# A change to a kernel

A Trainium2 kernel in raw Bass for eight cores. Each change is traced through the code before it is run; then its result is given, and at the end why.

## The inputs

From the reference program:

~~~python
kernel_name = 'mk_recurrent_d1_jaxref_2048_3e6a37'
~~~

The reference program's inputs, by name, type and shape, before any split over the cores:

~~~text
L0_attn_x: float32 [8, 2048, 2048]
L0_attn_Wq: float32 [2048, 4096]
L0_attn_Wk: float32 [2048, 1024]
L0_attn_Wv: float32 [2048, 512]
L0_attn_Wo: float32 [2048, 2048]
L0_attn_lq1: float32 [16, 128]
L0_attn_lq2: float32 [16, 128]
L0_attn_lk1: float32 [16, 128]
L0_attn_lk2: float32 [16, 128]
L0_attn_rms_w: float32 [128]
L0_ffn_w_up: float32 [4096, 2048]
L0_ffn_w_down: float32 [2048, 4096]
~~~

## The kernel

This version passes the check below. Parts that the changes do not touch are left out, as marked.

~~~python
import itertools
import numpy as np
import ml_dtypes
import concourse.bass as bass
import concourse.mybir as mybir
from concourse.bass_utils import run_bass_kernel_spmd
from concourse.alu_op_type import AluOpType as AO
from contextlib import ExitStack
F32 = mybir.dt.float32
BF16 = mybir.dt.bfloat16
I8 = mybir.dt.int8
W8 = mybir.dt.float8e4
# ... lines 13 to 67 left out
def build_program():
# ... lines 69 to 101 left out
    with ExitStack() as st:
        sbuf = lambda n, sh, ty: st.enter_context(nc.sbuf_tensor(n, sh, ty))
        sem = lambda n: st.enter_context(nc.semaphore(n))
# ... lines 105 to 115 left out
        h128f_s = sbuf("h128f_s", [128, 128], F32)
# ... lines 117 to 121 left out
        ones_s = sbuf("ones_s", [128, 128], F32)
# ... lines 123 to 134 left out
def _lambda(nc, sem, dve, g):
    loaded, mul, mm, ex, sub, rep = (sem("l_" + n) for n in
                                     ("ld", "mul", "mm", "ex", "sub", "rep"))
    with ExitStack() as ph:
        sb = lambda n, sh: ph.enter_context(nc.sbuf_tensor(n, sh, F32))
        pt = lambda n: ph.enter_context(nc.psum_tensor(n, [128, 512], F32))
# ... lines 141 to 143 left out
        loads = [(g["tri_s"], g["trid"]), (g["h128b_s"], g["h128bd"]),
                 (g["h128f_s"], g["h128fd"]), (g["idn_s"], g["idnd"]),
                 (g["onr"], g["ones_rd"]), (g["onc"], g["ones_cd"]),
                 (g["rms_s"], g["rmswd"]), (g["eps1_s"], g["eps1d"]),
                 (g["ones_s"], g["onesd"]), (g["epsidn_s"], g["epsidnd"]),
                 (g["idf_s"], g["idfd"]), (g["nh128b_s"], g["nh128bd"])] + list(zip(l, g["lqk"]))
        with nc.Block() as blk:
# ... lines 151 to 174 left out
            def _(e):
# ... lines 176 to 179 left out
                e.copy(out=g["neglam"][:, :], in_=p2[:, 0:16]).then_inc(rep, 1)
def _front(nc, sem, dve, g):
    ld = [sem(f"n_ld{i}") for i in range(3)]
    var, sdv, ngd, xnd, tp, xe = (sem("n_" + n) for n in ("var", "sd", "ng", "xn", "tp", "xe"))
    mm, ev, bf, mxd, mt, dgd, rep, qd, cvd = (
        sem("h_" + n) for n in ("mm", "ev", "bf", "mx", "mt", "dg", "rep", "q", "cv"))
# ... lines 186 to 191 left out
    with ExitStack() as ph:
        sb = lambda n, sh, ty=F32: ph.enter_context(nc.sbuf_tensor(n, sh, ty))
        two = lambda n, sh, ty=F32: [sb(f"{n}{i}", sh, ty) for i in range(2)]
        pt = lambda n, sh, ty=F32: ph.enter_context(nc.psum_tensor(n, sh, ty))
        xt = [sb(f"xt{i}", [128, 2048]) for i in range(3)]
        bst, mv, sd, rstd, negmr = (two(n, [128, k]) for n, k in
                                    (("bst", 24), ("mv", 2), ("sd", 1), ("rstd", 1), ("negmr", 1)))
        xnb, xnT = two("xnb", [128, 2048], BF16), two("xnT", [128, 16, 512], BF16)
        W = two("nW", [128, 16, 512])
        mx, diag, rm1 = sb("nmx", [128, 512]), sb("ndiag", [128, 512]), sb("rm1", [128, 4])
        qi, qbf = sb("nqi", [128, 16, 512], I8), two("nqbf", [128, 16, 512], BF16)
# ... lines 203 to 207 left out
        psH = [pt(f"psNH{i}", [128, 512]) for i in range(4)]
        psX, psR = pt("psNX", [128, 512]), pt("psNR", [128, 512])
        with nc.Block() as blk:
# ... lines 211 to 255 left out
            def _(e):
# ... lines 257 to 268 left out
                def hadamard(c):
                    e.wait_ge(xe, 8 * c + 8)
                    for k in range(8):
                        for a in range(2):
                            n = 16 * c + 2 * k + a
                            if n >= 4:
                                e.wait_ge(bf if a else ev, (n - 4) // 2 + 1)
                            for b in range(8):
                                h = g["nh128b_s"] if bin(k & b).count("1") % 2 else g["h128b_s"]
                                op = e.matmul(psH[n % 4][:, :], h[:, :], xnT[c % 2][:, 8 * a + b, :],
                                              start=(b == 0), stop=(b == 7))
                            op.then_inc(mm, 1)
                def scale(c):
                    e.wait_ge(mxd, c + 1)
                    for i in range(4):
                        op = e.transpose(psX[:, i * 128:(i + 1) * 128], mx[:, i * 128:(i + 1) * 128],
# ... lines 285 to 287 left out
                    if c:
                        e.wait_ge(qd, c)
                    e.matmul(psR[:, :], g["ones_s"][:, :], diag[:, :], start=True,
# ... lines 291 to 293 left out
                for c in range(4):
                    hadamard(c)
# ... lines 296 to 298 left out
                for k in range(2):
                    e.wait_ge(col, k + 1)
                    e.matmul(psH[k][0:1, 0:1], g["onc"][:, :], cols[k][:, :],
                             start=True, stop=True).then_inc(wmm, 1)
                for k in range(2):
                    e.wait_ge(rt, k + 1)
                    e.matmul(psH[2 + k][:, 0:1], g["onr"][:, :], rtmp[k][:, :],
                             start=True, stop=True).then_inc(wmm, 1)
                e.wait_ge(rt, 3)
                e.matmul(psX[:, 0:1], g["onr"][:, :], g["combo"][:, :],
                         start=True, stop=True).then_inc(wmm, 1)
            @blk.scalar
            def _(e):
                def evacuate(t):
# ... lines 313 to 316 left out
                    for i in range(2):
                        e.wait_ge(tp, 2 * t + i + 1)
                        e.copy(out=xnT[c % 2][:, 8 * i:8 * i + 8, (t % 4) * 128:(t % 4 + 1) * 128],
# ... lines 320 to 334 left out
                def half(c):
                    if c >= 2:
                        e.wait_ge(qd, c - 1)
                    for k in range(8):
                        e.wait_ge(mm, 16 * c + 2 * k + 1)
                        e.copy(out=W[c % 2][:, k, :], in_=psH[2 * k % 4][:, :]).then_inc(ev, 1)
                def widen(c):
                    e.wait_ge(qd, c + 1)
                    if c >= 2:
                        e.wait_ge(qst[c % 2], 64 * (c // 2))
                    for q in range(4):
                        e.copy(out=qbf[c % 2][:, 4 * q:4 * q + 4, :],
# ... lines 347 to 356 left out
                for k, src in enumerate((psH[2], psH[3], psX)):
                    e.wait_ge(wmm, 3 + k)
                    e.copy(out=rws[k][:, :], in_=src[:, 0:1]).then_inc(wrep, 1)
            @blk.vector
            def _(e):
# ... lines 362 to 388 left out
                def last_stage(c):
                    Wc = W[c % 2]
                    for k in range(8):
                        n = 16 * c + 2 * k + 1
                        e.wait_ge(mm, n + 1)
                        e.wait_ge(ev, 8 * c + k + 1)
                        dve(e, e.tensor_tensor(Wc[:, 8 + k, :], Wc[:, k, :], psH[n % 4][:, :],
                                               AO.subtract))
                        op = e.tensor_tensor(Wc[:, k, :], Wc[:, k, :], psH[n % 4][:, :], AO.add)
# ... lines 398 to 406 left out
                def quantise(c):
                    m1 = g["m1c"][:, 4 * c:4 * c + 4]
                    e.wait_ge(mt, c + 1)
                    dve(e, e.tensor_reduce(m1, psX[:, :].rearrange("p (i c) -> p i c", i=4),
# ... lines 411 to 415 left out
                    for i in range(4):
                        op = e.tensor_scalar(diag[:, i * 128:(i + 1) * 128], g["idf_s"][:, :],
# ... lines 418 to 423 left out
                    for q in range(4):
                        op = e.tensor_tensor(qi[:, 4 * q:4 * q + 4, :], W[c % 2][:, 4 * q:4 * q + 4, :],
                                             psR[:, :].unsqueeze(1).broadcast_to([128, 4, 512]), AO.mult)
                    op.then_inc(qd, 1)
# ... lines 428 to 439 left out
                for k in range(2):
                    e.wait_ge(wmm, k + 1)
                    dve(e, e.tensor_scalar(ws[k][:, :], psH[k][0:1, 0:1], 1.0 / NW_ELEM, 1e-5,
# ... lines 443 to 448 left out
def _project(nc, sem, dve, g):
    tab, mm, ev, vtp, vcp, rope = (
        sem("p_" + n) for n in ("tab", "mm", "ev", "vtp", "vcp", "rope"))
# ... lines 452 to 460 left out
    with ExitStack() as ph:
        sb = lambda n, sh, ty=F32: ph.enter_context(nc.sbuf_tensor(n, sh, ty))
# ... lines 463 to 475 left out
        w8i = [sb(f"w8i{i}", [128, 2, 512], I8) for i in range(2)]
# ... lines 477 to 500 left out
        with nc.Block() as blk:
# ... lines 502 to 578 left out
            def _(e):
                nv = 0
                for gr, tc, kind, h, c, n, r in order():
# ... lines 582 to 586 left out
                    if n >= 4:
                        e.wait_ge(ev, ev_total(n - 3))
# ... lines 589 to 595 left out
                    if kind == "v":
                        e.wait_ge(ev, n + 1)
# ... lines 598 to 604 left out
            def _(e):
# ... lines 606 to 612 left out
                for gr, tc, kind, h, c, n, r in order():
# ... lines 614 to 617 left out
                    if kind == "v":
                        if nv:
                            e.wait_ge(vtp, nv)
                        e.copy(out=vbfb[:, :], in_=psP[n % 4][:, :]).then_inc(ev, 1)
                        for i in range(4):
# ... lines 623 to 625 left out
                            e.copy(out=vstg[i][:, :], in_=psV[i][:, 0:128]).then_inc(vcp, 1)
                            nv += 1
                    else:
# ... lines 629 to 631 left out
                        e.copy(out=Xc[b][:, :], in_=psP[n % 4][:, :])
                        e.copy(out=Xs[b][0:64, :], in_=psP[n % 4][64:128, :])
                        e.copy(out=Xs[b][64:128, :], in_=psP[n % 4][0:64, :]).then_inc(ev, 1)
            @blk.vector
            def _(e):
# ... lines 637 to 647 left out
                for gr, tc, kind, h, c, n, r in order():
# ... lines 649 to 655 left out
                    e.wait_ge(ev, n + 1)
# ... lines 657 to 661 left out
def _attention(nc, sem, dve, attT, g):
# ... lines 663 to 665 left out
    av, ar, sqd, ss, lnd, rsd, atd = (sem("a_" + n) for n in
                                      ("av", "ar", "sq", "ss", "ln", "rs", "at"))
    kT_h, qT_h, v_h, tri_s, idn_s = g["kT_h"], g["qT_h"], g["v_h"], g["tri_s"], g["idn_s"]
    NT, NM, SK = 256, 64, 2
    with ExitStack() as ph:
        sb = lambda n, sh, ty=F32: ph.enter_context(nc.sbuf_tensor(n, sh, ty))
        pt = lambda n, sh, ty=F32: ph.enter_context(nc.psum_tensor(n, sh, ty))
# ... lines 673 to 688 left out
        pieces, first = [], [0]
        for t in range(NT):
            qt = t % 16
            pieces.append([(b, min(8, qt + 1 - b)) for b in range(0, qt + 1, 8)])
            first.append(first[-1] + len(pieces[t]))
        with nc.Block() as blk:
            @blk.sync
            def _(e):
                for h in range(16):
# ... lines 698 to 706 left out
                    if h >= 2:
                        e.wait_ge(en[1], first[16 * (h - 1)])
# ... lines 709 to 711 left out
            def _(e):
                def energies(t):
# ... lines 714 to 719 left out
                    for i, (b, nb) in enumerate(pieces[t]):
                        n = first[t] + i
                        for c in range(2):
                            if n:
                                e.wait_ge(ex[c], n)
                            for b4 in range(0, nb, 4):
                                k = min(4, nb - b4)
                                col = c * T + (b + b4) * 128
                                diag = b + b4 + k == qt + 1
                                op = e.matmul(psE[c][:, b4 * 128:(b4 + k) * 128],
                                              qp[:, c * T + qt * 128:c * T + (qt + 1) * 128],
                                              kp[:, col:col + k * 128], start=True, stop=not diag)
                                if diag:
# ... lines 733 to 735 left out
                def turn(t):
                    for i, (b, nb) in enumerate(pieces[t]):
                        n = first[t] + i
# ... lines 739 to 746 left out
                def values(m, part):
                    gr, nk = m // 16, 4 * (m % 4) + 4
                    lo, hi = nk * part // 3, nk * (part + 1) // 3
                    if part == 0:
                        e.wait_ge(tv, first[4 * m + 4])
# ... lines 752 to 759 left out
                def sumsq(m):
# ... lines 761 to 764 left out
                    e.matmul(psSS[:, :], g["ones_s"][:, :], sqb[m % 2][:, :], start=True, stop=False)
                    e.matmul(psSS[:, :], g["ones_s"][:, :], dz[m % 2][:, :],
# ... lines 767 to 780 left out
            def _(e):
                def first_exp(t):
                    if t >= 4:
                        e.wait_ge(ysd, t - 3)
                    for i, (b, nb) in enumerate(pieces[t]):
                        n = first[t] + i
# ... lines 787 to 792 left out
                def second_exp(t):
                    ks, r = (t % 16 + 1) * 128, t % 4
                    e.wait_ge(dif, t + 1)
                    if t >= 2:
                        e.wait_ge(tp, first[t - 1])
# ... lines 798 to 822 left out
            def _(e):
                def combine(t):
                    h, ks, r = t // 16, (t % 16 + 1) * 128, t % 4
                    one, two, four = slice(r, r + 1), slice(2 * r, 2 * r + 2), 4 * r
                    e0, e1 = eb[0][t % 4], eb[1][t % 3]
                    e.wait_ge(ex[0], first[t + 1])
                    e.wait_ge(ex[1], first[t + 1])
                    z = Za[:, four:four + 2]
                    if len(pieces[t]) == 2:
                        dve(e, e.tensor_add(Zs[:, two], z, Za[:, four + 2:four + 4]))
                        z = Zs[:, two]
                    dve(e, e.reciprocal(R[:, two], z))
# ... lines 835 to 840 left out
                def evacuate(t):
                    m, q = t // 4, t % 4
                    for i, (b, nb) in enumerate(pieces[t]):
                        n = first[t] + i
# ... lines 845 to 873 left out
            def _(e):
                def diagonal(t):
                    qt = t % 16
                    e.wait_ge(ex[0], first[t + 1])
# ... lines 878 to 880 left out
                    m, q, r = t // 4, t % 4, t % 4
                    e.wait_ge(ysd, t + 1)
                    if m >= 2:
                        e.wait_ge(ss, m - 1)
                    e.tensor_scalar(dz[m % 2][:, q * 128:(q + 1) * 128], g["epsidn_s"][:, :],
                                    Z2[:, r:r + 1], Z2[:, r:r + 1],
                                    AO.mult, AO.mult).then_inc(dzd, 1)
                def squares(m):
                    e.wait_ge(ar, m + 1)
                    if m >= 2:
                        e.wait_ge(ss, m - 1)
                    e.tensor_tensor(sqb[m % 2][:, :], araw[m % 2][:, :], araw[m % 2][:, :],
                                    AO.mult).then_inc(sqd, 1)
                for s in range(NT + 14):
                    if s < NT:
                        diagonal(s)
                    if s >= SK + 1 and s - SK - 1 < NT:
                        eps_diagonal(s - SK - 1)
                    m, part = divmod(s - 9, 4)
                    if part == 0 and 0 <= m < NM:
                        squares(m)
def _wo(nc, sem, attT, g):
    mm, ev = sem("o_mm"), sem("o_ev")
    wl = [sem(f"o_wl{i}") for i in range(2)]
    sto = [sem(f"o_st{i}") for i in range(4)]
    wo, s_h = g["wo"], g["s_h"]
    with ExitStack() as ph:
        wos = [ph.enter_context(nc.sbuf_tensor(f"wos{i}", [128, 16, 512], BF16)) for i in range(2)]
        sstg = [ph.enter_context(nc.sbuf_tensor(f"sstg{i}", [128, 512], BF16)) for i in range(4)]
        psS = [ph.enter_context(nc.psum_tensor(f"psS{i}", [128, 512], F32)) for i in range(4)]
        with nc.Block() as blk:
            @blk.gpsimd
            def _(e):
                for ch in range(4):
                    if ch >= 2:
                        e.wait_ge(mm, 16 * (ch - 1))
                    for k in range(0, 16, 4):
                        e.dma_start(out=wos[ch % 2][:, k:k + 4, :],
                                    in_=wo[k * 128:(k + 4) * 128, ch * 512:(ch + 1) * 512]
                                    .rearrange("(k p) c -> p k c", p=128)).then_inc(wl[ch % 2], 16)
            @blk.tensor
            def _(e):
                for ch in range(4):
                    e.wait_ge(wl[ch % 2], 64 * (ch // 2 + 1))
                    for t in range(16):
                        n = 16 * ch + t
                        if n >= 4:
                            e.wait_ge(ev, n - 3)
                        for k in range(16):
                            op = e.matmul(psS[n % 4][:, :],
                                          attT[:, k * T + t * 128:k * T + (t + 1) * 128],
                                          wos[ch % 2][:, k, :], start=(k == 0), stop=(k == 15))
                        op.then_inc(mm, 1)
            @blk.scalar
            def _(e):
                for n in range(64):
                    e.wait_ge(mm, n + 1)
                    if n >= 4:
                        e.wait_ge(sto[n % 4], 16 * (n // 4))
                    e.copy(out=sstg[n % 4][:, :], in_=psS[n % 4][:, :]).then_inc(ev, 1)
            @blk.sync
            def _(e):
                for n in range(64):
                    ch, t = n // 16, n % 16
                    e.wait_ge(ev, n + 1)
                    e.dma_start(out=s_h[t * 128:(t + 1) * 128, ch * 512:(ch + 1) * 512],
                                in_=sstg[n % 4][:, :]).then_inc(sto[n % 4], 16)
                for i in range(4):
                    e.wait_ge(sto[i], 16 * 16)
def _ffn(nc, sem, dve, g):
    xl, rl, sq, mm, hm, ev, qd, cv = (sem("f_" + n) for n in
                                      ("xl", "rl", "sq", "mm", "hm", "ev", "q", "cv"))
    mxd, mt, dgd, rep, bet = (sem("f_" + n) for n in ("mx", "mt", "dg", "rep", "bet"))
    dm, sg, pm, pa = (sem("f_" + n) for n in ("dm", "sg", "pm", "pa"))
    ul = [sem(f"f_ul{i}") for i in range(3)]
    dl = [sem(f"f_dl{i}") for i in range(3)]
    xsl, osl = ([sem(f"f_{n}{i}") for i in range(2)] for n in ("xs", "os"))
    x, out, s_h, xq_h, wu8, wd8 = (g[n] for n in ("x", "out", "s_h", "xq_h", "wu8_h", "wd8_h"))
    NG = 32
    with ExitStack() as ph:
# ... lines 961 to 967 stand in the diff
        rb = [sb(f"rb{i}", [128, 512]) for i in range(2)]
        h2b = [sb(f"h2b{i}", [128, 512]) for i in range(2)]
        mx, diag = sb("fmx", [128, 512]), sb("fdiag", [128, 512])
        mxh = [sb(f"mxh{i}", [128, 512]) for i in range(2)]
        m2, rm2, least = (sb(n, [128, 4]) for n in ("m2", "rm2", "least"))
        beta = [sb(f"beta{i}", [128, 4]) for i in range(2)]
        gb = [sb(f"gb{i}", [128, 512]) for i in range(2)]
        sx = sb("fsx", [128, 4, 512], BF16)
        xo = [sb(f"fxo{i}", [128, 4, 512]) for i in range(2)]
        psU = [pt(f"psU{i}", [128, 512]) for i in range(2)]
        psH = [pt(f"psHf{i}", [128, 512]) for i in range(2)]
        psD = [pt(f"psD{i}", [128, 512]) for i in range(4)]
        psX, psR = psU[0], psH[1]
        plan, where, spare = [], list(range(8)), [8, 9]
        for r in range(8):
            pairs = {1: [(0, 1)], 3: [(2, 3), (0, 2), (1, 3)], 5: [(4, 5)],
                     7: [(6, 7), (4, 6), (5, 7), (0, 4), (1, 5), (2, 6), (3, 7)]}.get(r, [])
            plan.append((r, spare[0], []))
            for i, j in pairs:
                plan[-1][2].append((where[i], where[j], spare[0], spare[1]))
                where[i], where[j], spare[0], spare[1] = spare[0], spare[1], where[i], where[j]
        turns = sorted(range(8), key=lambda r: where[r])
        free_at = [max(1, sum(p <= q for p in where)) for q in range(8)]
        with nc.Block() as blk:
            @blk.sync
            def _(e):
                def up_weights(c, o):
                    n = NG * c + o
                    if n >= 3:
                        e.wait_ge(mm, n - 2)
                    e.dma_start(out=upw[n % 3][:, :, :], in_=wu8[:, o, :, :]).then_inc(ul[n % 3], 16)
                def up_first(c):
                    if c:
                        e.wait_ge(mm, NG * c)
                    for q in range(4):
                        e.dma_start(out=xq[:, 4 * q:4 * q + 4, :],
                                    in_=xq_h.rearrange("p (f t) -> p f t", f=16)[
                                        :, 4 * q:4 * q + 4, c * 512:(c + 1) * 512]).then_inc(xl, 16)
                    for o in range(3):
                        up_weights(c, o)
                def down_weights(c, j):
                    n = 16 * c + j
                    if n >= 3:
                        e.wait_ge(dm, 4 * (n - 2))
                    e.dma_start(out=dnw[n % 3][:, :, :],
                                in_=wd8[:, j // 4, (j % 4) * 8:(j % 4 + 1) * 8, :]
                                ).then_inc(dl[n % 3], 16)
                def rows(c, eh):
                    j = 4 * c + eh
                    if j:
                        e.wait_ge(pm, 4 * j)
                    if j >= 2:
                        e.wait_ge(osl[j % 2], 16 * (j // 2))
                    cols = slice(eh * 512, (eh + 1) * 512)
                    toks = slice(c * 512, (c + 1) * 512)
                    e.dma_start(out=sx[:, :, :], in_=s_h[toks, cols].rearrange(
                        "(i p) c -> p i c", p=128)).then_inc(xsl[j % 2], 16)
                    e.dma_start(out=xo[j % 2][:, :, :], in_=x[toks, cols].rearrange(
                        "(i p) c -> p i c", p=128)).then_inc(xsl[j % 2], 16)
                def store(c, eh):
                    j = 4 * c + eh
                    e.wait_ge(pa, 4 * (j + 1))
                    e.dma_start(out=out[c * 512:(c + 1) * 512, eh * 512:(eh + 1) * 512].rearrange(
                        "(i p) c -> p i c", p=128), in_=xo[j % 2][:, :, :]).then_inc(osl[j % 2], 16)
                def down_first(c):
                    for j in range(3):
                        down_weights(c, j)
                    rows(c, 0)
                def down_rest(c):
                    for j in range(3, 16):
                        down_weights(c, j)
                        if j % 4 == 3 and j > 3:
                            store(c, j // 4 - 1)
                            rows(c, j // 4)
                        if j == 12 and c < 2:
                            up_first(c + 2)
                    if c == 2:
                        down_first(3)
                    store(c, 3)
                up_first(0)
                for o in range(3, NG):
                    up_weights(0, o)
                up_first(1)
                for c in range(1, 4):
                    for o in range(3, NG):
                        up_weights(c, o)
                        if o == NG - 2:
                            down_first(c - 1)
                    down_rest(c - 1)
                down_rest(3)
                for i in range(2):
                    e.wait_ge(osl[i], 16 * 8)
            @blk.tensor
            def _(e):
                def hadamard(n):
                    e.wait_ge(sq, n + 1)
                    if n >= 2:
# ... lines 1065 to 1071 stand in the diff
                    for o in range(NG):
                        n = NG * c + o
                        e.wait_ge(ul[n % 3], 16 * (n // 3 + 1))
                        if n >= 2:
                            e.wait_ge(rl, n - 1)
                        for f in range(16):
# ... lines 1078 to 1084 stand in the diff
                    e.wait_ge(mxd, c + 1)
                    e.wait_ge(rl, NG * (c + 1))
                    for i in range(4):
                        op = e.transpose(psX[:, i * 128:(i + 1) * 128], mx[:, i * 128:(i + 1) * 128],
                                         g["idf_s"][:, :])
                    op.then_inc(mt, 1)
                def spread_scale(c):
                    e.wait_ge(dgd, c + 1)
                    e.wait_ge(ev, NG * (c + 1))
                    e.matmul(psR[:, :], g["ones_s"][:, :], diag[:, :], start=True,
                             stop=True).then_inc(rep, 1)
                def down(c, between):
                    for j in range(16):
                        eh, k8 = j // 4, j % 4
                        n = 16 * c + j
                        e.wait_ge(dl[n % 3], 16 * (n // 3 + 1))
                        if eh == 0:
                            e.wait_ge(cv, 8 * c + 2 * k8 + 2)
                        for i in range(4):
# ... lines 1104 to 1110 stand in the diff
                        if j == 11:
                            between[0]()
# ... lines 1113 to 1120 stand in the diff
                down(3, (lambda: None, lambda: None))
            @blk.scalar
            def _(e):
                def leave(n):
                    e.wait_ge(hm, n + 1)
                    if n % 4 == 0 and n >= NG:
                        e.wait_ge(qd, 8 * (n // NG - 1) + free_at[n % NG // 4])
                    e.copy(out=W[:, n % NG, :], in_=psH[n % 2][:, :]).then_inc(ev, 1)
                def convert(c, r):
# ... lines 1130 to 1136 stand in the diff
                        e.wait_ge(mm, n + 1)
# ... lines 1138 to 1151 stand in the diff
                        i = m % 4
                        e.wait_ge(dm, 16 * (m // 4) + 12 + i + 1)
                        if m % 16 == 0:
                            e.wait_ge(bet, c + 1)
                        if m >= 2:
                            e.wait_ge(pa, m - 1)
                        e.activation(gb[m % 2][:, :], psD[i][:, :], AF.Silu,
                                     scale=beta[c % 2][:, i:i + 1]).then_inc(sg, 1)
                for c in range(4):
                    up(c)
                    if c:
                        gate(c - 1)
                for r in range(8):
                    convert(3, r)
                gate(3)
            @blk.vector
            def _(e):
                def inner(r, by):
                    a, t = W[:, 4 * r:4 * r + 4, :], W[:, 4 * by:4 * by + 4, :]
                    pa_, pt_ = (v.rearrange("p (i two) c -> p i two c", two=2) for v in (a, t))
                    e.tensor_tensor(pt_[:, :, 0, :], pa_[:, :, 0, :], pa_[:, :, 1, :], AO.add)
                    dve(e, e.tensor_tensor(pt_[:, :, 1, :], pa_[:, :, 0, :], pa_[:, :, 1, :],
                                           AO.subtract))
                    e.tensor_tensor(a[:, 0:2, :], t[:, 0:2, :], t[:, 2:4, :], AO.add)
                    dve(e, e.tensor_tensor(a[:, 2:4, :], t[:, 0:2, :], t[:, 2:4, :], AO.subtract))
                def outer(i, j, k, l):
                    a, b, p, m = (W[:, 4 * q:4 * q + 4, :] for q in (i, j, k, l))
                    e.tensor_tensor(p, a, b, AO.add)
                    dve(e, e.tensor_tensor(m, a, b, AO.subtract))
                reg = [W[:, 4 * q:4 * q + 4, :] for q in where]
                for c in range(4):
                    for r, by, pairs in plan:
                        e.wait_ge(ev, NG * c + 4 * r + 4)
                        inner(r, by)
                        for quad in pairs:
                            outer(*quad)
                    for r in range(8):
                        op = e.tensor_reduce(W[:, 4 * spare[r // 4] + r % 4, :],
                                             reg[r].rearrange("p t c -> p c t"), axis=AX, op=AO.max,
                                             apply_absolute_value=True)
                    dve(e, op)
                    for k in range(2):
                        op = e.tensor_reduce(mxh[k][:, :], W[:, 4 * spare[k]:4 * spare[k] + 4, :]
                                             .rearrange("p t c -> p c t"), axis=AX, op=AO.max)
                    dve(e, op)
                    m1, thr = g["m1c"][:, 4 * c:4 * c + 4], least[:, :]
                    dve(e, e.reciprocal(thr, m1))
                    dve(e, e.tensor_scalar(thr, thr, g["rwsu"][:, :], None, AO.mult))
                    dve(e, e.scalar_tensor_tensor(thr, thr, 64e-5 * 127.0 ** 2 * 2048.0, thr,
                                                  AO.mult, AO.mult))
                    if c:
                        e.wait_ge(mt, c)
                    e.tensor_tensor(mx[:, :], mxh[0][:, :], mxh[1][:, :], AO.max).then_inc(mxd, 1)
                    e.wait_ge(mt, c + 1)
                    dve(e, e.tensor_reduce(m2[:, :], psX[:, :].rearrange("p (i c) -> p i c", i=4),
                                           axis=AX, op=AO.max))
                    dve(e, e.tensor_tensor(m2[:, :], m2[:, :], thr, AO.max))
                    dve(e, e.reciprocal(rm2[:, :], m2[:, :]))
                    if c:
                        e.wait_ge(rep, c)
                    for i in range(4):
                        op = e.tensor_scalar(diag[:, i * 128:(i + 1) * 128], g["idf_s"][:, :],
                                             rm2[:, i:i + 1], 127.0, AO.mult, AO.mult)
                    op.then_inc(dgd, 1)
                    bt = beta[c % 2][:, :]
                    if c >= 2:
                        e.wait_ge(sg, 16 * (c - 1))
                    dve(e, e.tensor_tensor(bt, m1, m1, AO.mult))
                    dve(e, e.tensor_tensor(bt, bt, m2[:, :], AO.mult))
                    e.tensor_scalar(bt, bt, g["combo_s"][:, :], None, AO.mult).then_inc(bet, 1)
                    e.wait_ge(rep, c + 1)
                    if c:
                        e.wait_ge(cv, 8 * c)
                    for r in turns:
                        e.tensor_tensor(K2i[:, 4 * r:4 * r + 4, :], reg[r],
                                        psR[:, :].unsqueeze(1).broadcast_to([128, 4, 512]),
                                        AO.mult).then_inc(qd, 1)
            @blk.gpsimd
            def _(e):
                for m in range(64):
                    j, i = m // 4, m % 4
                    e.wait_ge(sg, m + 1)
                    if i == 0:
                        e.wait_ge(xsl[j % 2], 32 * (j // 2 + 1))
                    e.tensor_tensor(gb[m % 2][:, :], gb[m % 2][:, :], sx[:, i, :],
                                    AO.mult).then_inc(pm, 1)
                    e.wait_ge(pm, m + 1)
                    e.tensor_tensor(xo[j % 2][:, i, :], gb[m % 2][:, :], xo[j % 2][:, i, :],
                                    AO.add).then_inc(pa, 1)
def _prep_inputs(L0_attn_x, L0_attn_Wq, L0_attn_Wk, L0_attn_Wv, L0_attn_Wo,
                 L0_attn_lq1, L0_attn_lq2, L0_attn_lk1, L0_attn_lk2,
                 L0_attn_rms_w, L0_ffn_w_up, L0_ffn_w_down):
    cons = _host_consts()
    f32 = np.float32
    wq = np.ascontiguousarray(np.asarray(L0_attn_Wq, dtype=f32)[:, _perm_cols(H)])
    wk = np.ascontiguousarray(np.asarray(L0_attn_Wk, dtype=f32)[:, _perm_cols(KVH)])
    wv = np.ascontiguousarray(np.asarray(L0_attn_Wv, dtype=f32))
    wo = np.ascontiguousarray(np.asarray(L0_attn_Wo, dtype=f32))
    wupT = np.ascontiguousarray(np.asarray(L0_ffn_w_up, dtype=f32).T)
    wdnT = np.ascontiguousarray(np.asarray(L0_ffn_w_down, dtype=f32).T)
    base = {
        "wq": wq, "wk": wk, "wv": wv, "wo": wo, "wupT": wupT, "wdnT": wdnT,
        "lq1": np.ascontiguousarray(np.asarray(L0_attn_lq1, dtype=f32).T),
        "lq2": np.ascontiguousarray(np.asarray(L0_attn_lq2, dtype=f32).T),
        "lk1": np.ascontiguousarray(np.asarray(L0_attn_lk1, dtype=f32).T),
        "lk2": np.ascontiguousarray(np.asarray(L0_attn_lk2, dtype=f32).T),
        "rmsw": np.ascontiguousarray(np.asarray(L0_attn_rms_w, dtype=f32).reshape(128, 1)),
        "c_lo": cons["c_lo"], "s_lo": cons["s_lo"],
        "c_hi": cons["c_hi"], "s_hi": cons["s_hi"],
        "trid": cons["tri"], "h128bd": cons["h128b"], "nh128bd": cons["nh128b"], "h128fd": cons["h128f"],
        "idnd": cons["idn"], "ones_rd": cons["ones_r"], "ones_cd": cons["ones_c"],
        "eps1d": np.full((128, 1), 1e-5, dtype=f32),
        "onesd": cons["ones"], "epsidnd": cons["epsidn"],
        "idfd": np.eye(128, dtype=f32),
    }
    xs = np.asarray(L0_attn_x, dtype=f32)
    in_maps = []
    for b in range(8):
        m = dict(base)
        m["x"] = np.ascontiguousarray(xs[b])
        in_maps.append(m)
    return in_maps
def kernel(L0_attn_x, L0_attn_Wq, L0_attn_Wk, L0_attn_Wv, L0_attn_Wo,
           L0_attn_lq1, L0_attn_lq2, L0_attn_lk1, L0_attn_lk2,
           L0_attn_rms_w, L0_ffn_w_up, L0_ffn_w_down):
    in_maps = _prep_inputs(L0_attn_x, L0_attn_Wq, L0_attn_Wk, L0_attn_Wv, L0_attn_Wo,
                           L0_attn_lq1, L0_attn_lq2, L0_attn_lk1, L0_attn_lk2,
                           L0_attn_rms_w, L0_ffn_w_up, L0_ffn_w_down)
    nc = build_program()
    res = run_bass_kernel_spmd(nc, in_maps, core_ids=list(range(8)))
    return np.stack([res.results[b]["out"] for b in range(8)], axis=0)
~~~

## The check

Each version is built for the chip and then run in the instruction-level simulator with its race detector on. The run must end, and the outputs must be finite and agree with the reference within bounds. A version can fail by a data race, a semaphore race, a deadlock, NaN or inf, wrong values, a read of memory that it has not written, or a refusal by the build. The simulator fills memory that was never written with NaN and refuses most reads of bytes that still belong to an earlier tile. The race detector takes semaphore waits and drains, with what follows from them, as order. Queue order serves between TensorE's matmuls and transposes, except in the row-tile case below; on another engine it does not order a compute instruction's write after an earlier compute instruction's read, whatever the distance. It also counts as data races, when nothing orders them, two engines on one PSUM bank and 32-partition quadrant, reads included; two matmuls from different row tiles of one tiling mode into one bank and quadrant; and two Pool instructions in which different Q7 cores both read or both write the same 16 partitions, the cores being counted from each operand's start partition. A wait on an engine's compute instruction covers its earlier compute instructions. Most reads of SBUF or PSUM bytes last written under another tensor's name are refused, padding included.

## Change 1, to the kernel above

~~~diff
--- before.py
+++ after.py
@@ -961,7 +961,8 @@
         sb = lambda n, sh, ty=F32: ph.enter_context(nc.sbuf_tensor(n, sh, ty))
         pt = lambda n, sh, ty=F32: ph.enter_context(nc.psum_tensor(n, sh, ty))
         W = sb("fW", [128, 40, 512])
-        K2, K2i = sb("K2", [128, 32, 512], BF16), sb("K2i", [128, 32, 512], I8)
+        early = sb("K2", [128, 16, 512])
+        K2, K2i = early[:, :, :].bitcast(BF16), sb("K2i", [128, 32, 512], I8)
         xq = sb("fxq", [128, 16, 512], BF16)
         upw = [sb(f"upw{i}", [128, 16, 128], W8) for i in range(3)]
         dnw = [sb(f"dnw{i}", [128, 8, 512], W8) for i in range(3)]
@@ -1065,7 +1066,8 @@
                         e.wait_ge(ev, n - 1)
                     if n % NG == 1 and n > NG:
                         e.wait_ge(qd, 8 * (n // NG))
-                    e.matmul(psH[n % 2][:, :], g["h128f_s"][:, :], h2b[n % 2][:, :],
+                    h2 = early[:, n - NG, :] if NG <= n < NG + 16 else h2b[n % 2][:, :]
+                    e.matmul(psH[n % 2][:, :], g["h128f_s"][:, :], h2,
                              start=True, stop=True).then_inc(hm, 1)
                 def up(c):
                     e.wait_ge(xl, 64 * (c + 1))
@@ -1078,7 +1080,14 @@
                             op = e.matmul(psU[n % 2][:, :], upw[n % 3][:, f, :], xq[:, f, :],
                                           start=(f == 0), stop=(f == 15))
                         op.then_inc(mm, 1)
-                        if o:
+                        if c == 1 and o < 16:
+                            if o == 12:
+                                turn_max(0)
+                                spread_scale(0)
+                            if o == 15:
+                                for k in range(15):
+                                    hadamard(NG + k)
+                        elif o:
                             hadamard(n - 1)
                     hadamard(NG * c + NG - 1)
                 def turn_max(c):
@@ -1104,7 +1113,8 @@
                             if k8 == 0 and 4 * c + eh:
                                 e.wait_ge(sg, 4 * (4 * c + eh - 1) + i + 1)
                             for k in range(8):
-                                op = e.matmul(psD[i][:, :], K2[:, 8 * k8 + k, i * 128:(i + 1) * 128],
+                                op = e.matmul(psD[i][:, :], K2[:, 4 * k8 + k // 2, (k % 2) * 512 + i * 128:
+                                                     (k % 2) * 512 + (i + 1) * 128],
                                               dnw[n % 3][:, k, :], start=(k8 == 0 and k == 0),
                                               stop=(k8 == 3 and k == 7))
                             op.then_inc(dm, 1)
@@ -1113,8 +1123,6 @@
                         if j == 13:
                             between[1]()
                 up(0)
-                turn_max(0)
-                spread_scale(0)
                 for c in range(1, 4):
                     up(c)
                     down(c - 1, (lambda: turn_max(c), lambda: spread_scale(c)))
@@ -1130,7 +1138,9 @@
                     e.wait_ge(qd, 8 * c + turns.index(r) + 1)
                     if c:
                         e.wait_ge(dm, 64 * c)
-                    e.copy(out=K2[:, 4 * r:4 * r + 4, :], in_=K2i[:, 4 * r:4 * r + 4, :]).then_inc(cv, 1)
+                    e.copy(out=K2[:, 2 * r:2 * r + 2, :],
+                           in_=K2i[:, 4 * r:4 * r + 4, :].rearrange("p (i two) c -> p i (two c)", two=2)
+                           ).then_inc(cv, 1)
                 def up(c):
                     for o in range(NG):
                         n = NG * c + o
@@ -1138,14 +1148,24 @@
                         if n >= 2:
                             e.wait_ge(sq, n - 1)
                         e.activation(rb[n % 2][:, :], psU[n % 2][:, :], AF.Relu).then_inc(rl, 1)
-                        if o:
-                            leave(n - 1)
+                        if c == 1 and o < 16:
+                            h2 = early[:, o, :]
+                        else:
+                            h2 = h2b[n % 2][:, :]
+                            if c == 1 and o == 16:
+                                for k in range(15):
+                                    leave(NG + k)
+                            if o:
+                                leave(n - 1)
+                            if n >= 2:
+                                e.wait_ge(hm, n - 1)
                         e.wait_ge(rl, n + 1)
-                        if n >= 2:
-                            e.wait_ge(hm, n - 1)
-                        e.activation(h2b[n % 2][:, :], rb[n % 2][:, :], AF.Square).then_inc(sq, 1)
-                        if c and 1 <= o <= 8:
-                            convert(c - 1, o - 1)
+                        e.activation(h2, rb[n % 2][:, :], AF.Square).then_inc(sq, 1)
+                        first = 18 if c == 1 else 1
+                        if c and first <= o < first + 8:
+                            if c == 1 and o == first:
+                                e.wait_ge(hm, NG + 16)
+                            convert(c - 1, o - first)
                     leave(NG * c + NG - 1)
                 def gate(c):
                     for m in range(16 * c, 16 * c + 16):
~~~

### Trace

1. The hunks, in order.
 - SBUF: K2 becomes a BF16 view of `early`, an F32 tensor [128,16,512] under the name "K2".
 - PE `hadamard`: for n 32..47 the moving operand is `early[:, n - NG, :]`.
 - PE `up`: for c=1, o<16 the per-step hadamard goes. `turn_max(0)` and `spread_scale(0)` come at o=12, and hadamards 32..46 at o=15.
 - PE `down`: new K2 indices.
 - PE top level: the two calls after `up(0)` go.
 - ACT `convert`: K2 rows are paired.
 - ACT `up`: for c=1, o<16 squares go to `early`; leaves 32..46 move to o=16; converts move to o=18..25 behind `hm` 48.

2. Is the view the right size and index? F32 gives 16·512·4 = 32768 bytes per partition, the same as BF16 32·512·2. The BF16 view is [128,16,1024]. Row 8·k8+k goes to row 4·k8+k//2, half k%2. For k8=3, k=7 that is row 15, columns 512..1023. `convert` r=7 writes rows 14..15 from K2i rows 28..31, with shapes [128,2,1024] on both sides. The index maps agree, and the SBUF size does not grow.

3. Is `early` written before it is read, and is it free before `convert`? ACT squares o=0..15 into `early` rows 0..15, raising `sq` to 33..48. `hadamard(n)` waits `e.wait_ge(sq, n + 1)`, so n=32 needs 33 and n=47 needs 48. The first convert waits `e.wait_ge(hm, NG + 16)`, that is 48, so every hadamard reading `early` (32..47) is done. Both sides close on these waits.

4. `turn_max(0)` at o=12. It writes `psX`, from `psX, psR = psU[0], psH[1]`. At c=1, o=12, n = 44, and the matmul writes `psU[n % 2]`, which is psU[0], and raises `mm` to 45. `turn_max(0)` follows at once with `e.wait_ge(mxd, c + 1)` at 1 and `e.wait_ge(rl, NG * (c + 1))` at 32. The four transposes then write psX, the bank that still holds output 44.

5. Does any wait put the Relu of 44 before those transposes? That Relu reads psU[0] on ACT after `mm` 45 and raises `rl` to 45. Matmul 44 itself waited `e.wait_ge(rl, n - 1)`, which is 43, covering Relus 0..42. The wait inside `turn_max` asks only 32. The remaining route is `mxd`: DVE raises it after `e.wait_ge(ev, NG * c + 4 * r + 4)`, at most 32. `ev` 32 comes from `leave(31)` at the end of ACT's `up(0)`, before ACT starts n=32. DVE has no wait at that point that covers Relu 44.

6. So PE writes bank psU[0] on all 128 partitions while ACT's read of the same bank is unordered. In time DVE's maxima may well come later than the Relu, but no semaphore says so. The Trainium skill's PSUM page asks for a semaphore guard by bank and quadrant, and states that a TensorE write and a ScalarE read together there raise `PSUM_COLLISION`. Before the change the calls stood after `up(0)`, where the last writer of psU[0] was n=30 and `rl` 32 covered it. That cover is gone at o=12.

7. The rest of the o=12 block. DVE reduces psX after `mt` 1, then raises `dgd`. `spread_scale(0)` waits `dgd` 1 before PE goes on, so matmul 46 into psU[0] comes after DVE's read. psR is psH[1], last filled by hadamard 31; `ev` 32 covers its evacuation. Hadamard 33 into psH[1] waits `qd` 8, so DVE's reads of psR are over. These close.

8. The o=15 block, PE side. After matmul 47 (`mm` 48), hadamards 32..46 run. Hadamard 32 needs `ev` 31 and hadamard 33 needs `ev` 32, both met by `up(0)`. Hadamard 34 needs `e.wait_ge(ev, n - 1)`, which is 33, so `leave(32)` must have run.

9. The o=15 block, ACT side. For o<16 no leave is issued. `leave(NG + k)` starts at o=16, after `e.wait_ge(mm, n + 1)` with n=48, i.e. `mm` 49, and after that Relu. `mm` 49 comes from PE's matmul at o=16, which is queued after all fifteen hadamards. PE waits for `ev` 33 at hadamard 34; ACT waits for `mm` 49. Only `leave` increments `f_ev`, and only PE's up matmuls increment `f_mm`. Neither can move, on any schedule: a second fault, a deadlock.

10. Could the cycle stop PE before the transposes? No. PE reaches o=12 with `rl` 43 available, since ACT's squares to `early` for o<16 need only `rl` and relus need `mm` and `sq`. `mxd` 1 needs only `ev` 32 and DVE's own work. The transposes and Relu 44 both execute before hadamard 34 is reached.

11. Remaining places, briefly. ACT's rb reuse still has `e.wait_ge(sq, n - 1)`. From o=16 the square into h2b waits `hm` n−1, after the leaves, and h2b's earlier reader, hadamard 31, lies inside that count. The converts at o=18..25 still precede `down(0)`'s reads through `cv`.

12. Two faults stand. The unordered PE write against ACT's read in psU[0] at n=44 exists on every schedule, as no chain joins the two, and it executes first. The PE/ACT cycle at hadamard 34 follows later and is just as certain. With the detector judging accesses as they run, the expected first report is the data race on that PSUM bank; the hang is the alternative if the stop is reported ahead of the race.

Verdict before the run: it fails with a data race (chance of passing: 2 in 100).

### Result

The version failed with a data race.

~~~text
PsumBankConflict: PSUM bank conflict (core 0): PE WRITE(psU0) and the earlier Activation READ(psU0) both use PSUM bank 0, partitions 0-31, and nothing orders them: the earlier instruction is Activation instruction #2143 and engine PE is only synchronized with Activation instructions through #2139.
Prior Instruction I-32817 : ACT Activation out=[dt.float32@rb0_set:[[512, 128], [1, 512]]] in=[dt.float32@psU0_set:[[512, 128], [1, 512]], 0, 1, 0] func=ActivationFunctionType.Relu  update:S[f_rl]++1
Current Instruction I-28492 :  PE Matmult out=[dt.float32@psU0_set:[[512, 128], [1, 128]]] in=[dt.float32@idf_s_set:[[128, 128], [1, 128]], dt.float32@fmx_set:[[512, 128], [1, 128]]] start_tensor_calc=True stop_tensor_calc=True is_transpose=True tile_size=(128, 128) tile_position=(0, 0) 
~~~

## Trying a fix

Step 5 found it: the PE write to psU0 is the first transpose of `turn_max(0)`, and Activation instruction #2143 is Relu 44, past the ordered #2139. Supply `rl` 45 there. Steps 8 and 9's deadlock also needs leaves 32..46 before ACT waits for `mm` 49.

~~~diff
--- before.py
+++ after.py
@@ -1083,4 +1083,5 @@
                         if c == 1 and o < 16:
                             if o == 12:
+                                e.wait_ge(rl, n + 1)
                                 turn_max(0)
                                 spread_scale(0)
@@ -1153,7 +1154,4 @@
                         else:
                             h2 = h2b[n % 2][:, :]
-                            if c == 1 and o == 16:
-                                for k in range(15):
-                                    leave(NG + k)
                             if o:
                                 leave(n - 1)
@@ -1162,4 +1160,7 @@
                         e.wait_ge(rl, n + 1)
                         e.activation(h2, rb[n % 2][:, :], AF.Square).then_inc(sq, 1)
+                        if c == 1 and o == 15:
+                            for k in range(15):
+                                leave(NG + k)
                         first = 18 if c == 1 else 1
                         if c and first <= o < first + 8:
~~~

`rl` 45 needs only `mm` 45 and earlier squares, so the new wait closes the bank conflict without a cycle. After Square 47, ACT and PE can alternate leaves and hadamards 32..46; `qd` 8 needs only `rep` 1 from o=12. Hadamard 47 and its leave stay at o=16. Counts and SBUF are unchanged. The remaining risk is the K2 view and later order, which the first stop left unrun. Chance of passing: 88 in 100.

The patched version passed the check.

The run confirms that no race, hang or wrong value remains in the simulator; the patched version was not run on a chip. It cures the fault: PE now waits for the Relu whose bank it borrows. The block stays at o=12 and gives up only PE's start of the transposes before that Relu ends. The moved leaves cure the predicted cycle, but no run tested either hunk alone. The text before the patch asks for more than the cycle needs: hadamard 46 waits `ev` 45, so only leaves 32..44 have to come before ACT waits for `mm` 49. The patch moves 45 and 46 with them.

## Why change 1 failed

The rule for the race, from the Trainium skill's PSUM page: accesses of two engines to one bank and quadrant need a semaphore between them.

The rule for the cycle, which no run showed: an evacuation that PE waits for must not stand in ACT's queue behind a wait for a later PE matmul.

On a chip a real overlap raises `PSUM_COLLISION` or loses output 44, but DVE's long work before `mxd` may keep them apart (not run).

The trace in hindsight. The verdict before the run was right, and by the true cause. Steps 4 and 5 decided it and hold.

The result settles step 12's doubt over order: the race is reported before the hang.

The second fault, steps 8 and 9, holds on the printed code, though no run reached it. The patched version lacks it: the fifteen leaves follow the square at o=15, which needs only `mm` 48.

To carry over. When a block that borrows a PSUM bank is moved into the loop that cycles that bank, recount its wait against the trip it now follows: the reader of that bank's latest output must be inside the count, or be ordered by another wait. Then check that evacuations that the moved work waits for do not stand behind a later trip.
